# A change to a kernel

A Trainium2 kernel in raw Bass. Each change is traced through the code before it is run; then its result is given, and at the end why.

## The inputs

From the reference program:

~~~python
kernel_name = 'mk_adj_resnorm_d2_adj_r2_402dfb'
_drawn_inputs = setup_inputs
def setup_inputs(seed: int=0):
    np.random.seed(seed)
    _w = jnp.asarray
    def _rec_inputs():
        import jax
        import jax.numpy as jnp
        _gk = jax.random.key(seed)
        x = -0.0005207 + 1.001 * jax.random.normal(jax.random.fold_in(_gk, 1), (8192, 128), jnp.float32)
        _a = jax.random.bernoulli(jax.random.fold_in(_gk, 2), 0.000976562, (8192, 8192))
        _a = jnp.logical_or(_a, jnp.swapaxes(_a, -1, -2))
        _a = jnp.logical_or(_a, jnp.eye(8192, dtype=bool))
        _af = _a.astype(jnp.float32)
        _af = _af * jax.random.uniform(jax.random.fold_in(_gk, 3), (8192, 8192), jnp.float32, 0.05, 1)
        adj = _af
        return (x, adj)
    x, adj = _rec_inputs()
    def _L0_gnn_setup():
        import jax, jax.numpy as jnp
        import numpy as np
        N = 8192
        F_IN = 128
        F_OUT = 128
        key = jax.random.key(seed)
        k1, k2, k3, k4 = jax.random.split(key, 4)
        x = jax.random.normal(k1, (N, F_IN), dtype=jnp.float32)
        adj = jax.random.uniform(k2, (N, N), dtype=jnp.float32)
        bound = 1.0 / np.sqrt(2 * F_IN)
        W = jax.random.uniform(k3, (F_OUT, 2 * F_IN), minval=-bound, maxval=bound, dtype=jnp.float32)
        b = jax.random.uniform(k4, (F_OUT,), minval=-bound, maxval=bound, dtype=jnp.float32)
        return {'x': x, 'adj': adj, 'W': W, 'b': b}
    _L0_gnn_all = _L0_gnn_setup()
    _L0_gnn_in = {k: v for k, v in _L0_gnn_all.items() if k in ('W', 'b')}
    del _L0_gnn_all
    def _L1_gnn_setup():
        import jax, jax.numpy as jnp
        import numpy as np
        N = 4096
        IN_DIM = 128
        OUT_DIM = 128
        EDGE_P = 0.002
        key = jax.random.key(seed)
        k1, k2, k3, k4 = jax.random.split(key, 4)
        H = jax.random.normal(k1, (N, IN_DIM), dtype=jnp.float32)
        A = (jax.random.uniform(k2, (N, N)) < EDGE_P).astype(jnp.float32)
        limit = np.sqrt(6.0 / (IN_DIM + OUT_DIM)).astype(np.float32)
        W = jax.random.uniform(k3, (OUT_DIM, IN_DIM), minval=-limit, maxval=limit, dtype=jnp.float32)
        bound = 1.0 / np.sqrt(IN_DIM)
        b = jax.random.uniform(k4, (OUT_DIM,), minval=-bound, maxval=bound, dtype=jnp.float32)
        return {'H': H, 'A': A, 'W': W, 'b': b}
    _L1_gnn_all = _L1_gnn_setup()
    _L1_gnn_in = {k: v for k, v in _L1_gnn_all.items() if k in ('W', 'b')}
    del _L1_gnn_all
    return {'x': x, 'adj': adj, 'L0_gnn_W': _L0_gnn_in['W'], 'L0_gnn_b': _L0_gnn_in['b'], 'L1_gnn_W': _L1_gnn_in['W'], 'L1_gnn_b': _L1_gnn_in['b']}
def setup_inputs(seed=0):
    import zlib
    import numpy as np
    out = dict(_drawn_inputs(seed))
    spreads = {}
    factors = {}
    for name, (base, spread) in spreads.items():
        noise = np.random.default_rng([zlib.crc32(name.encode()), seed]).standard_normal(out[name].shape)
        drawn = base * np.exp(spread * noise) if base else spread * noise
        out[name] = jnp.asarray(drawn.astype(out[name].dtype))
    for name, factor in factors.items():
        out[name] = (out[name] * factor).astype(out[name].dtype)
    return out
~~~

## The kernel

This version passes the check below.

~~~python
import concourse.bass as bass
from concourse import mybir
from contextlib import ExitStack, nullcontext
P = 128
F = 128
MB = 512
KC = MB // P
SB = 4
RAW = 4
HALF = KC // 2
RING = 4
EPS = 1e-5
TINY = 1.2e-38
def two_layers(nc, tiles, x_t, w0_t, w1_t, b0, b1, eye, out):
    fp32, fp32r = mybir.dt.float32, mybir.dt.float32r
    ALU, ACT = mybir.AluOpType, mybir.ActivationFunctionType
    N = x_t.shape[1]
    NB = N // MB
    NS = NB // SB
    HALVES = 2 * NB
    XLOADS = RAW
    XCOLS = N // XLOADS
    LAST = F - 1
    ROWS1 = [(0, 0, 1), (0, 1, SB), (1, 0, 1), (1, 1, SB)] + [(s, 0, SB) for s in range(2, NS)]
    FIRST = HALVES // 2
    def row_tiles(s):
        return NB + SB * s
    def base1(s):
        return sum(SB * row_tiles(t) for t in range(s))
    def late_rows(s):
        return sum(SB * t for t in range(s))
    def row_halves(s):
        order = [(None, q) for q in range(FIRST)]
        order += [(u, q) for u in range(s) for q in range(2 * SB)]
        order += [(None, q) for q in range(FIRST, HALVES)]
        return [(k, u, q) for k, (u, q) in enumerate(order)]
    def column(q):
        return (q // 2 - SB) % NB
    def releases(s, r):
        return late_rows(s) + r * s + (SB * (s - 1) + r)
    PAIRS = [(0, 1), (1, NB // 2)]
    BASE2 = base1(NS)
    USUAL = dict(add=0, turn=1, low=3, fetch=4, norm=5, scale=7, g=8, round=9, split=10)
    EARLY = dict(add=0, turn=1, fetch=2, norm=2, low=3, g=4, scale=5, round=5, split=6)
    FINISH = dict(add=1, turn=2, relu=6, residual=7, scale=9)
    def pair_halves(first):
        order = [(0, q) for q in range(2 * SB)] + [(1, q) for q in range(2 * SB)]
        if first:
            order = order[:2 * SB - 2] + order[2 * SB:2 * SB + 2] + order[2 * SB - 2:2 * SB] + order[2 * SB + 2:]
        return [(k, row, q) for k, (row, q) in enumerate(order)]
    def finish_steps(first, k, pair):
        steps = []
        for name, after in FINISH.items():
            if first:
                if k == 2 * SB + 2 + after:
                    steps.append((name, 0))
            elif k % (2 * SB) == after % (2 * SB):
                steps.append((name, pair * 2 + k // (2 * SB) - 1 - after // (2 * SB)))
        return steps[::-1]
    LEFT0 = [name for name, after in FINISH.items() if 4 * SB <= 2 * SB + 2 + after and after < 2 * SB]
    LEFT_LAST = [name for name, after in FINISH.items() if after >= 2 * SB]
    def span(eng, lo, hi):
        return nullcontext(lo) if hi - lo == 1 else eng.Fori(lo, hi)
    x1_spill = nc.dram_tensor("x1_spill", (NB, P, KC * F), fp32, kind="Internal").ap()
    low_spill = nc.dram_tensor("low_spill", (NB, P, MB), fp32, kind="Internal").ap()
    out_v = out.rearrange("(i c p) f -> i p c f", c=KC, p=P)
    ctx = ExitStack()
    with ctx:
        def sb(name, shape, dt=fp32):
            return ctx.enter_context(nc.sbuf_tensor(name, shape, dt))
        def pb(name):
            return ctx.enter_context(nc.psum_tensor(name, [P, MB], fp32))
        def sem(name):
            return ctx.enter_context(nc.semaphore(name))
        z_hi = sb("z_hi", [P, NB, KC, F], fp32r)
        z_lo = sb("z_lo", [P, NB, KC, F], fp32r)
        g_hi = sb("g_hi", [P, NB, KC, F], fp32r)
        g_lo = sb("g_lo", [P, NB, KC, F], fp32r)
        raw = sb("raw", [P, RAW, KC * MB])
        a_hi = sb("a_hi", [P, RING, HALF, MB], fp32r)
        a_lo = sb("a_lo", [P, RING, HALF, MB], fp32r)
        acc_t = sb("acc_t", [P, MB])
        feat = sb("feat", [P, KC * F])
        x1 = sb("x1", [P, KC, F])
        h = sb("h", [P, KC, F])
        wide = sb("wide", [P, KC * F])
        low = sb("low", [P, MB])
        ws_t = sb("ws_t", [P, F])
        w1_sb = sb("w1_sb", [P, F])
        ident = sb("ident", [P, P])
        ident_r = sb("ident_r", [P, P], fp32r)
        averager = sb("averager", [P, P])
        not_last = sb("not_last", [P, 1])
        b1_bc = sb("b1_bc", [P, F])
        b0_col = sb("b0_col", [P, 1])
        b0_last = sb("b0_last", [P, 1])
        stats = sb("stats", [P, KC, 6])
        mean_var = sb("mean_var", [P, KC, 2])
        deg = sb("deg", [P, KC])
        deg_pos = sb("deg_pos", [P, KC])
        pow_in = sb("pow_in", [P, 2 * KC])
        pow_out = sb("pow_out", [P, 2 * KC])
        minus_half = sb("minus_half", [P, 2 * KC])
        dinv = sb("dinv", [P, NB * KC])
        wn_t = feat[:, 0:F]
        g_raw = wide[:, :].rearrange("p (c f) -> p c f", c=KC)
        x1_back = z_hi[:, :, :, :].bitcast(fp32)
        low_back = z_lo[:, :, :, :].bitcast(fp32).rearrange("p j c f -> p j (c f)")
        relu_v = feat[:, :].rearrange("p (c f) -> p c f", c=KC)
        acc0 = pb("acc0")
        acc1 = pb("acc1")
        acc2 = pb("acc2")
        ps_tr = pb("ps_tr")
        ps_hw = pb("ps_hw")
        ps_mean = pb("ps_mean")
        ps_late = [pb(f"ps_late{n}") for n in range(2)]
        ps_z = [*ps_late, ps_tr, ps_hw]
        tr_v = ps_tr[:, :].rearrange("p (c f) -> p c f", c=KC)
        hw_v = ps_hw[:, :].rearrange("p (c f) -> p c f", c=KC)
        s_const = sem("const_loaded")
        s_b0 = sem("b0_loaded")
        s_fill = sem("constants_filled")
        s_idr = sem("ident_r_ready")
        s_wnld = sem("wn_loaded")
        s_wn = sem("wn_shifted")
        s_w = sem("weights_shifted")
        s_raw = [sem(f"raw_loaded{n}") for n in range(RAW)]
        s_zp = sem("z_in_psum")
        s_zh = sem("z_hi_ready")
        s_z = sem("z_ready")
        s_hi = sem("a_hi_ready")
        s_lo = sem("a_lo_ready")
        s_used = sem("half_used")
        s_xt = sem("x_t_loaded")
        s_row = sem("layer0_row_done")
        s_ht = sem("h_t_ready")
        s_tr = sem("h_in_psum")
        s_h = sem("h_ready")
        s_stat = sem("stats_ready")
        s_rstd = sem("rstd_ready")
        s_dinv = sem("dinv_ready")
        s_x1 = sem("x1_ready")
        s_x1st = sem("x1_stored")
        s_hw = sem("hw_in_psum")
        s_gr = sem("g_raw_ready")
        s_gh = sem("g_hi_ready")
        s_g = sem("g_ready")
        s_lowown = sem("own_low_copied")
        s_lowsum = sem("late_low_summed")
        s_lateld = sem("late_low_loaded")
        s_latest = sem("late_low_stored")
        s_lowst = sem("low_stored")
        s_back = sem("x1_and_low_back")
        s_wmean = sem("w1_mean_in_psum")
        s_oa = sem("first_half_copied")
        s_ot = sem("acc_t_ready")
        s_relu = sem("relu_ready")
        s_y = sem("y_ready")
        s_x1free = sem("x1_free")
        s_lowfree = sem("low_free")
        s_yfree = sem("y_free")
        s_yst = sem("y_stored")
        s_dve = sem("dve_step")
        s_pool = sem("pool_step")
        s_apart = sem("wait_apart")
        block = ctx.enter_context(nc.Block())
        @block.sync
        def _(sp):
            def load_x(n):
                sp.dma_start(raw[:, n, 0:XCOLS], x_t[:, n * XCOLS:(n + 1) * XCOLS]).then_inc(s_raw[n], 16)
            sp.dma_start(wn_t, w0_t[F:2 * F, :]).then_inc(s_wnld, 16)
            load_x(0)
            sp.dma_start(ws_t[:, :], w0_t[0:F, :]).then_inc(s_const, 16)
            sp.dma_start(w1_sb[:, :], w1_t).then_inc(s_const, 16)
            sp.dma_start(ident[:, :], eye).then_inc(s_const, 16)
            sp.dma_start(b1_bc[:, :], b1.to_broadcast([P, F])).then_inc(s_const, 16)
            sp.dma_start(b0_col[:, :], b0).then_inc(s_const, 16)
            sp.dma_start(b0_last[:, :], b0[LAST:F, :].to_broadcast([P, 1])).then_inc(s_const, 16)
            for n in range(1, XLOADS):
                load_x(n)
            def load(used, n, tile):
                if not (isinstance(used, int) and used == 0):
                    sp.wait_ge(s_lo, 2 * used + 2 * (n - RAW) + 2)
                sp.dma_start(raw[:, n, :], tiles[bass.ds(tile, 1), :, :].rearrange("o p n -> p (o n)")
                             ).then_inc(s_raw[n], 16)
            for n in range(RAW):
                sp.wait_ge(s_zp, (n + 1) * (NB // XLOADS))
                load(0, n, n)
            with sp.Fori(1, SB * NB // RAW) as quad:
                for n in range(RAW):
                    load(quad * RAW, n, quad * RAW + n)
            for s in range(1, NS):
                with sp.Fori(0, SB) as r:
                    used = base1(s) + r * row_tiles(s)
                    row = SB * s + r
                    for k in range(0, row_tiles(s), RAW):
                        late = k // RAW - FIRST // 2 // RAW
                        if late < 0:
                            tile = row * NB + k
                        elif late < s:
                            tile = (SB * late + r) * NB + SB * s
                        else:
                            tile = row * NB + k - RAW * s
                        for n in range(RAW):
                            load(used + k, n, tile + n)
            for k, row, q in pair_halves(True)[::2]:
                used = BASE2 + k // 2
                load(used - used % RAW, used % RAW, row * NB + q // 2)
            with sp.Fori(2, NB) as row:
                for n in range(RAW):
                    load(BASE2 + SB * row, n, row * NB + n)
        @block.scalar
        def _(act):
            act.sem_inc(s_relu, 1)
            for j in range(NB):
                act.wait_ge(s_zp, j + 1)
                nc.scalar.activation(z_hi[:, j, :, 0:LAST],
                                     ps_z[j % len(ps_z)][:, :].rearrange("p (c f) -> p c f", c=KC)[:, :, 0:LAST],
                                     ACT.Copy).then_inc(s_zh, 1)
            act.wait_ge(s_const, 6 * 16)
            nc.scalar.activation(ident_r[:, :], ident[:, :], ACT.Copy).then_inc(s_idr, 1)
            def split(done, t, hh):
                if hh == 0:
                    act.wait_ge(s_raw[t % RAW], (16 // RAW) * done + 16 * (t // RAW + 2))
                q = 2 * done + 2 * t + hh
                if not (isinstance(q, int) and q < RING):
                    act.wait_ge(s_used, q - RING + 1)
                n = (2 * t + hh) % RING
                nc.scalar.activation(a_hi[:, n, :, :],
                                     raw[:, t % RAW, hh * HALF * MB:(hh + 1) * HALF * MB]
                                     .rearrange("p (c m) -> p c m", c=HALF), ACT.Copy).then_inc(s_hi, 1)
            def copy_first(used, row):
                act.wait_ge(s_used, used)
                if not (isinstance(row, int) and row == 0):
                    act.wait_ge(s_hw, row)
                nc.scalar.activation(acc_t[:, :], acc0[:, :], ACT.Identity, bias=b0_col[:, 0:1]
                                     ).then_inc(s_oa, 1)
            def fetch_h(row):
                act.wait_ge(s_tr, row + 1)
                nc.scalar.activation(deg[:, :], tr_v[:, :, LAST], ACT.Copy)
                nc.scalar.activation(h[:, :, 0:LAST], tr_v[:, :, 0:LAST], ACT.Copy).then_inc(s_h, 1)
            def round_g(row):
                act.wait_ge(s_gr, row + 1)
                nc.scalar.activation(g_hi[:, bass.ds(row, 1), :, :].rearrange("p o c f -> p (o c) f"),
                                     g_raw, ACT.Copy).then_inc(s_gh, 1)
            def layer0_steps(when, q, used, low_before, row):
                if q == when["low"] and low_before is not None:
                    act.wait_ge(s_used, used)
                    act.wait_ge(s_lowfree, low_before)
                    nc.scalar.activation(low[:, :], acc1[:, :], ACT.Copy).then_inc(s_lowown, 1)
                if q == when["fetch"]:
                    fetch_h(row)
                if q == when["round"]:
                    round_g(row)
            for s, lo, hi in ROWS1:
                with span(act, lo, hi) as r:
                    row = SB * s + r
                    used = base1(s) + r * row_tiles(s)
                    for k, u, q in row_halves(s):
                        split(used, k // 2, k % 2)
                        if u is None and s + lo > 0:
                            layer0_steps(USUAL, q, 2 * used,
                                         releases(s, r) if SB * s + lo > SB else None, row - 1)
                        if u is None and q == FIRST + 2:
                            copy_first(2 * used + FIRST, row)
            def relu(row):
                act.wait_ge(s_tr, NB + row + 1)
                act.wait_ge(s_stat, NB + row)
                for c in range(KC):
                    last = nc.scalar.activation(relu_v[:, c, :], tr_v[:, c, :], ACT.Relu,
                                                scale=dinv[:, bass.ds(row * KC + c, 1)])
                last.then_inc(s_relu, 1)
            for lo, hi in PAIRS:
                first = lo == 0
                with span(act, lo, hi) as pair:
                    for k, _, _ in pair_halves(first):
                        split(BASE2 + pair * 2 * SB, k // 2, k % 2)
                        if first:
                            layer0_steps(EARLY, k, 2 * BASE2, releases(NS, 0), NB - 1)
                        for name, row in finish_steps(first, k, pair):
                            if name == "relu":
                                relu(row)
                    if first and "relu" in LEFT0:
                        relu(0)
            relu(NB - 1)
        @block.vector
        def _(dve):
            dve.wait_ge(s_wnld, 16)
            nc.vector.tensor_scalar(wn_t[:, 0:LAST], wn_t[:, 0:LAST], wn_t[:, LAST:F], None, ALU.subtract
                                    ).then_inc(s_wn, 1)
            nc.vector.memset(z_hi[:, :, :, LAST:F].bitcast(fp32), 1.0)
            nc.vector.memset(z_lo[:, :, :, LAST:F].bitcast(fp32), 0.0)
            nc.vector.memset(h[:, :, LAST:F], 0.0)
            nc.vector.memset(averager[:, :], 1.0 / F)
            nc.vector.memset(minus_half[:, :], -0.5).then_inc(s_fill, 1)
            for j in range(NB):
                dve.wait_ge(s_zh, j + 1)
                nc.vector.tensor_tensor(z_lo[:, j, :, 0:LAST],
                                        ps_z[j % len(ps_z)][:, :].rearrange("p (c f) -> p c f", c=KC)[:, :, 0:LAST],
                                        z_hi[:, j, :, 0:LAST].bitcast(fp32), ALU.subtract).then_inc(s_z, 1)
            dve.wait_ge(s_const, 6 * 16)
            nc.vector.tensor_scalar(ws_t[:, 0:LAST], ws_t[:, 0:LAST], ws_t[:, LAST:F], None, ALU.subtract)
            nc.vector.tensor_scalar(not_last[:, :], ident[:, LAST:P], -1.0, 1.0, ALU.mult, ALU.add)
            nc.vector.tensor_scalar(b0_col[:, :], b0_col[:, :], b0_last[:, 0:1], None, ALU.subtract
                                    ).then_inc(s_dve, 1)
            dve.wait_ge(s_dve, 1)
            nc.vector.tensor_tensor(b0_col[:, :], b0_col[:, :], ident[:, LAST:P], ALU.add)
            nc.vector.memset(ws_t[:, LAST:F], 0.0).then_inc(s_dve, 1)
            dve.wait_ge(s_dve, 2)
            nc.vector.tensor_tensor(ws_t[:, 0:LAST], ws_t[:, 0:LAST], ident[:, 0:LAST], ALU.add
                                    ).then_inc(s_dve, 1)
            dve.wait_ge(s_dve, 3)
            nc.vector.tensor_scalar(ws_t[:, 0:LAST], ws_t[:, 0:LAST], ident[:, LAST:P], None, ALU.subtract)
            dve.wait_ge(s_wmean, 1)
            nc.vector.tensor_tensor(w1_sb[:, :], w1_sb[:, :], ps_mean[:, 0:F], ALU.subtract).then_inc(s_dve, 1)
            dve.wait_ge(s_dve, 4)
            nc.vector.tensor_scalar(w1_sb[:, :], w1_sb[:, :], not_last[:, 0:1], None, ALU.mult
                                    ).then_inc(s_w, 1)
            def split(done, t, hh):
                dve.wait_ge(s_hi, 2 * done + 2 * t + hh + 1)
                n = (2 * t + hh) % RING
                nc.vector.tensor_tensor(a_lo[:, n, :, :],
                                        raw[:, t % RAW, hh * HALF * MB:(hh + 1) * HALF * MB]
                                        .rearrange("p (c m) -> p c m", c=HALF),
                                        a_hi[:, n, :, :].bitcast(fp32), ALU.subtract).then_inc(s_lo, 1)
            START = 4
            def statistics(filled, count, step):
                dve.wait_ge(filled, count)
                for c in range(KC):
                    last = nc.vector.bn_stats(stats[:, c, :], h[:, c, :])
                last.then_inc(s_dve, 1)
                dve.wait_ge(s_dve, step)
                dve.sem_inc(s_apart, 1)
                for c in range(KC):
                    last = nc.vector.bn_aggr(mean_var[:, c, :], stats[:, c, :])
                last.then_inc(s_stat, 1)
            def normalise(dst, signal, count):
                dve.wait_ge(s_rstd, count)
                for c in range(KC):
                    last = nc.vector.tensor_scalar(dst[:, c, :], h[:, c, :], mean_var[:, c, 0:1],
                                                   pow_out[:, c:c + 1], ALU.subtract, ALU.mult)
                last.then_inc(signal, 1)
            def add_second(row):
                dve.wait_ge(s_row, row + 1)
                dve.wait_ge(s_oa, row + 1)
                nc.vector.tensor_tensor(acc_t[:, :], acc2[:, :], acc_t[:, :], ALU.add).then_inc(s_ht, 1)
            def norm_out(row):
                dve.wait_ge(s_x1free, row + 1)
                normalise(x1, s_x1, row + 1)
            def make_g(row):
                dve.wait_ge(s_hw, row + 1)
                dve.wait_ge(s_rstd, row + 1)
                for c in range(KC):
                    last = nc.vector.scalar_tensor_tensor(g_raw[:, c, :], hw_v[:, c, :], pow_out[:, c:c + 1],
                                                          b1_bc[:, :], ALU.mult, ALU.add)
                last.then_inc(s_dve, 1)
                dve.wait_ge(s_dve, 2 * row + START + 2)
                dve.wait_ge(s_dinv, row + 2)
                nc.vector.tensor_tensor(g_raw, g_raw,
                                        dinv[:, bass.ds(row * KC, KC)].unsqueeze(2).to_broadcast([P, KC, F]),
                                        ALU.mult).then_inc(s_gr, 1)
            def split_g(row):
                dve.wait_ge(s_gh, row + 1)
                nc.vector.tensor_tensor(
                    g_lo[:, bass.ds(row, 1), :, :].rearrange("p o c f -> p (o c) f"), g_raw,
                    g_hi[:, bass.ds(row, 1), :, :].rearrange("p o c f -> p (o c) f").bitcast(fp32),
                    ALU.subtract).then_inc(s_g, 1)
            def layer0_steps(when, q, row):
                if q == when["add"]:
                    add_second(row)
                if q == when["norm"]:
                    statistics(s_h, row + 1, 2 * row + START + 1)
                if q == when["scale"]:
                    norm_out(row)
                if q == when["g"]:
                    make_g(row)
                if q == when["split"]:
                    split_g(row)
            def sum_late(s, r, u, end):
                late = late_rows(s) + r * s + u
                dve.wait_ge(s_used, end)
                if s == 1:
                    dve.wait_ge(s_lowfree, releases(s, r) + 1)
                    nc.vector.tensor_copy(low[:, :], ps_late[u % 2][:, :]).then_inc(s_lowsum, 1)
                else:
                    dve.wait_ge(s_lateld, 16 * (late - SB + 1))
                    nc.vector.tensor_tensor(low[:, :], ps_late[u % 2][:, :], low[:, :], ALU.add
                                            ).then_inc(s_lowsum, 1)
            for s, lo, hi in ROWS1:
                with span(dve, lo, hi) as r:
                    row = SB * s + r
                    used = base1(s) + r * row_tiles(s)
                    for k, u, q in row_halves(s):
                        split(used, k // 2, k % 2)
                        if u is None and s + lo > 0:
                            layer0_steps(USUAL, q, row - 1)
                        if u is not None and u > 0 and q == 2:
                            sum_late(s, r, u - 1, 2 * used + FIRST + 2 * SB * u)
                        if s > 0 and u is None and q == FIRST + 2:
                            sum_late(s, r, s - 1, 2 * used + FIRST + 2 * SB * s)
            START2 = START + 2 * NB
            def add_low(bank, used, row):
                dve.wait_ge(s_used, used)
                dve.wait_ge(s_tr, NB + row)
                before = low[:, :].unsqueeze(1)
                if not (isinstance(row, int) and row == NB - 1):
                    before = low_back[:, bass.ds(row, 1), :]
                nc.vector.tensor_tensor(acc_t[:, :].unsqueeze(1), bank[:, :].unsqueeze(1), before, ALU.add
                                        ).then_inc(s_ot, 1)
            def residual(row):
                dve.wait_ge(s_relu, row + 2)
                from_x1 = x1[:, :, :]
                if not (isinstance(row, int) and row == NB - 1):
                    from_x1 = x1_back[:, bass.ds(row, 1), :, :].rearrange("p o c f -> p (o c) f")
                nc.vector.tensor_tensor(h[:, :, :], relu_v, from_x1, ALU.add).then_inc(s_dve, 1)
                statistics(s_dve, 2 * row + START2 + 1, 2 * row + START2 + 2)
            def finish(row):
                dve.wait_ge(s_yfree, row + 1)
                normalise(g_raw, s_y, NB + row + 1)
            for lo, hi in PAIRS:
                first = lo == 0
                with span(dve, lo, hi) as pair:
                    base = 2 * BASE2 + pair * 4 * SB
                    for k, _, _ in pair_halves(first):
                        split(BASE2 + pair * 2 * SB, k // 2, k % 2)
                        if first:
                            layer0_steps(EARLY, k, NB - 1)
                        for name, row in finish_steps(first, k, pair):
                            if name == "add":
                                if first:
                                    dve.wait_ge(s_back, 2 * 16 * (NB - 1))
                                bank = acc0 if first or k >= 2 * SB else acc1
                                add_low(bank, base + k - FINISH["add"], row)
                            if name == "residual":
                                residual(row)
                            if name == "scale":
                                finish(row)
                    if first and "residual" in LEFT0:
                        residual(0)
                    if first and "scale" in LEFT0:
                        finish(0)
            if "scale" in LEFT_LAST:
                finish(NB - 2)
            dve.wait_ge(s_lowown, NB - SB)
            add_low(acc1, 2 * BASE2 + 2 * SB * NB, NB - 1)
            residual(NB - 1)
            finish(NB - 1)
        @block.gpsimd
        def _(pool):
            for free in (s_dinv, s_x1free, s_lowfree, s_yfree):
                pool.sem_inc(free, 1)
            pool.wait_ge(s_fill, 1)
            def row_of(t, row):
                return t[bass.ds(row, 1), :, :].rearrange("o p n -> p (o n)")
            def powers1(row):
                pool.wait_ge(s_stat, row + 1)
                pool.sem_inc(s_apart, 1)
                nc.gpsimd.tensor_scalar(pow_in[:, 0:KC], mean_var[:, :, 1], EPS, None, ALU.add)
                nc.gpsimd.tensor_scalar(deg_pos[:, :], deg[:, :], 0.0, None, ALU.is_gt)
                nc.gpsimd.tensor_scalar(pow_in[:, KC:2 * KC], deg[:, :], TINY, None, ALU.max
                                        ).then_inc(s_pool, 1)
                pool.wait_ge(s_pool, row + 1)
                nc.gpsimd.tensor_tensor(pow_out[:, :], pow_in[:, :], minus_half[:, :], ALU.pow
                                        ).then_inc(s_rstd, 1)
                pool.wait_ge(s_rstd, row + 1)
                nc.gpsimd.tensor_tensor(dinv[:, bass.ds(row * KC, KC)], pow_out[:, KC:2 * KC], deg_pos[:, :],
                                        ALU.mult).then_inc(s_dinv, 1)
            def powers2(row):
                pool.wait_ge(s_stat, NB + row + 1)
                pool.sem_inc(s_apart, 1)
                nc.gpsimd.tensor_scalar(pow_in[:, 0:KC], mean_var[:, :, 1], EPS, None, ALU.add
                                        ).then_inc(s_pool, 1)
                pool.wait_ge(s_pool, NB + row + 1)
                nc.gpsimd.tensor_tensor(pow_out[:, 0:KC], pow_in[:, 0:KC], minus_half[:, 0:KC], ALU.pow
                                        ).then_inc(s_rstd, 1)
            def landed(stored, free, n):
                pool.wait_ge(stored, 16 * (n + 1))
                pool.sem_inc(free, 1)
            def store_x1(row):
                pool.wait_ge(s_x1, row + 1)
                pool.sem_inc(s_apart, 1)
                pool.dma_start(row_of(x1_spill, row), x1[:, :, :].rearrange("p c f -> p (c f)")
                               ).then_inc(s_x1st, 16)
            def load_xt(row):
                pool.wait_ge(s_g, row)
                pool.sem_inc(s_apart, 1)
                pool.dma_start(wide[:, :], x_t[:, bass.ds(row * MB, MB)]).then_inc(s_xt, 16)
            def store_own(row):
                pool.wait_ge(s_lowown, row - SB + 1)
                pool.sem_inc(s_apart, 1)
                pool.dma_start(row_of(low_spill, row), low[:, :]).then_inc(s_lowst, 16)
                landed(s_lowst, s_lowfree, row - SB)
            def late(s, r, u):
                n = late_rows(s) + r * s + u
                if s > 1:
                    pool.dma_start(low[:, :], row_of(low_spill, SB * u + r)).then_inc(s_lateld, 16)
                pool.wait_ge(s_lowsum, n + 1)
                pool.sem_inc(s_apart, 1)
                pool.dma_start(row_of(low_spill, SB * u + r), low[:, :]).then_inc(s_latest, 16)
                landed(s_latest, s_lowfree, n)
            def bring_back(columns, used):
                for n, j in enumerate(columns):
                    if j == NB - 1:
                        continue
                    pool.wait_ge(s_used, used + 2 * n + 2)
                    pool.dma_start(x1_back[:, j, :, :].rearrange("p c f -> p (c f)"), x1_spill[j, :, :]
                                   ).then_inc(s_back, 16)
                    pool.dma_start(low_back[:, j, :], low_spill[j, :, :]).then_inc(s_back, 16)
            for s, lo, hi in ROWS1[:-1] + [(NS - 1, 0, SB - 1), (NS - 1, SB - 1, SB)]:
                with span(pool, lo, hi) as r:
                    row = SB * s + r
                    bringing = lo == SB - 1 and s == NS - 1
                    used = 2 * base1(NS - 1) + 2 * (SB - 1) * row_tiles(NS - 1)
                    if s + lo > 0:
                        powers1(row - 1)
                        store_x1(row - 1)
                    if s * SB + lo > SB:
                        store_own(row - 1)
                    if s + lo > 0:
                        landed(s_x1st, s_x1free, row - 1)
                    load_xt(row)
                    if bringing:
                        bring_back([column(q) for q in range(0, 2 * SB, 2)], used)
                    for u in range(s):
                        late(s, r, u)
                    if bringing:
                        bring_back([column(q) for q in range(2 * SB, FIRST, 2)], used + 2 * SB)
                        bring_back([column(q) for q in range(FIRST, HALVES, 2)],
                                   used + FIRST + 2 * SB * (NS - 1))
            powers1(NB - 1)
            def store_y(row):
                pool.wait_ge(s_y, row + 1)
                pool.sem_inc(s_apart, 1)
                pool.dma_start(out_v[bass.ds(row, 1), :, :, :].rearrange("o p c f -> p (o c) f"), g_raw
                               ).then_inc(s_yst, 16)
            with pool.Fori(0, NB - 1) as row:
                powers2(row)
                store_y(row)
                landed(s_yst, s_yfree, row)
            powers2(NB - 1)
            store_y(NB - 1)
            landed(s_yst, s_yfree, NB - 1)
        @block.tensor
        def _(pe):
            pe.wait_ge(s_wn, 1)
            for j in range(NB):
                n = j // (NB // XLOADS)
                if j % (NB // XLOADS) == 0:
                    pe.wait_ge(s_raw[n], 16)
                if j >= len(ps_z):
                    pe.wait_ge(s_z, j - len(ps_z) + 1)
                for c in range(KC):
                    k0 = (j * KC + c) * P - n * XCOLS
                    last = nc.tensor.matmul(ps_z[j % len(ps_z)][:, c * F:(c + 1) * F], raw[:, n, k0:k0 + P], wn_t,
                                            start=True, stop=True)
                last.then_inc(s_zp, 1)
            pe.wait_ge(s_const, 6 * 16)
            pe.wait_ge(s_fill, 1)
            nc.tensor.matmul(ps_mean[:, 0:F], averager[:, :], w1_sb[:, :], start=True, stop=True
                             ).then_inc(s_wmean, 1)
            def high(acc, n, w, first):
                for c in range(HALF):
                    for k, part in enumerate((w[1], w[0])):
                        nc.tensor.matmul(acc[:, :], part[:, c, :], a_hi[:, n, c, :],
                                         start=first and c + k == 0, stop=False)
            def low_part(acc, n, w, final):
                for c in range(HALF):
                    last = nc.tensor.matmul(acc[:, :], w[0][:, c, :], a_lo[:, n, c, :], start=False,
                                            stop=final and c == HALF - 1)
                return last
            def chunks(hi, lo, j, hh):
                return [t[:, j, hh * HALF:(hh + 1) * HALF, :] for t in (hi, lo)]
            def add_x(row):
                pe.wait_ge(s_w, 1)
                pe.wait_ge(s_xt, 16 * (row + 1))
                nc.tensor.matmul(acc2[:, :], ws_t[:, :], wide[:, :], start=False, stop=True
                                 ).then_inc(s_row, 1)
            def transpose_h(row):
                pe.wait_ge(s_ht, row + 1)
                pe.wait_ge(s_dinv, row + 1)
                for c in range(KC):
                    last = nc.tensor.transpose(ps_tr[:, c * P:(c + 1) * P], acc_t[:, c * P:(c + 1) * P],
                                               ident[:, :])
                last.then_inc(s_tr, 1)
            def project_h(row):
                for c in range(KC):
                    last = nc.tensor.matmul(ps_hw[:, c * F:(c + 1) * F], acc_t[:, c * P:(c + 1) * P],
                                            w1_sb[:, :], start=True, stop=True)
                last.then_inc(s_hw, 1)
            def layer0_steps(when, q, row):
                if q == when["turn"]:
                    transpose_h(row)
                    project_h(row)
            for s, lo, hi in ROWS1:
                with span(pe, lo, hi) as r:
                    row = SB * s + r
                    used = 2 * base1(s) + 2 * row_tiles(s) * r
                    if s + lo == 0:
                        pe.wait_ge(s_z, NB)
                    for k, u, q in row_halves(s):
                        n = k % RING
                        if u is not None:
                            bank = ps_late[u % 2]
                            g = chunks(g_hi, g_lo, SB * (s - 1) + q // 2, q % 2)
                            if u == 0 and q == 0:
                                pe.wait_ge(s_g, SB * s)
                            if q == 0 and SB * s + lo > SB:
                                pe.wait_ge(s_lowsum, late_rows(s) + r * s + max(u - 1, 0))
                            pe.wait_ge(s_hi, used + k + 1)
                            high(bank, n, g, q == 0)
                            pe.wait_ge(s_lo, used + k + 1)
                            low_part(bank, n, g, q == 2 * SB - 1).then_inc(s_used, 1)
                            continue
                        j = column(q)
                        bank = acc0 if q < FIRST else acc2
                        final = q == HALVES - 1
                        if q == 0 and s + lo > 0:
                            pe.wait_ge(s_oa, row)
                        if q == FIRST and s + lo > 0:
                            pe.wait_ge(s_ht, row)
                        z = chunks(z_hi, z_lo, j, q % 2)
                        pe.wait_ge(s_hi, used + k + 1)
                        high(bank, n, z, q % FIRST == 0)
                        pe.wait_ge(s_lo, used + k + 1)
                        last = low_part(bank, n, z, q == FIRST - 1)
                        if j < SB * s:
                            if final:
                                add_x(row)
                            g = chunks(g_hi, g_lo, j, q % 2)
                            if j == 0 and q % 2 == 0:
                                pe.wait_ge(s_g, SB * s - 1)
                                pe.wait_ge(s_lowown, row - SB)
                            if j == SB * s - 1 and q % 2 == 0:
                                pe.wait_ge(s_g, SB * s)
                            high(acc1, n, g, j == 0 and q % 2 == 0)
                            last = low_part(acc1, n, g, j == SB * s - 1 and q % 2 == 1)
                        last.then_inc(s_used, 1)
                        if final and j >= SB * s:
                            add_x(row)
                        if s + lo > 0:
                            layer0_steps(USUAL, q, row - 1)
            def transpose_ag(row):
                pe.wait_ge(s_ot, row + 1)
                pe.wait_ge(s_relu, row + 1)
                for c in range(KC):
                    ps = ps_tr[:, c * P:(c + 1) * P]
                    nc.tensor.matmul(ps, acc_t[:, c * P:(c + 1) * P], ident[:, :], start=True, stop=False)
                    for g in (g_lo, g_hi):
                        last = nc.tensor.matmul(ps, ident_r[:, :],
                                                g[:, bass.ds(row, 1), c, :].rearrange("p o f -> p (o f)"),
                                                start=False, stop=g is g_hi)
                last.then_inc(s_tr, 1)
            for lo, hi in PAIRS:
                first = lo == 0
                with span(pe, lo, hi) as pair:
                    for k, second, q in pair_halves(first):
                        row = pair * 2 + second
                        bank = acc1 if second else acc0
                        half = 2 * BASE2 + pair * 4 * SB + k
                        if q == 0 and not first:
                            pe.wait_ge(s_ot, row - 1)
                        elif q == 0 and second:
                            pe.wait_ge(s_lowown, NB - SB)
                        elif q == 0:
                            pe.wait_ge(s_oa, NB)
                        if first and not second and q == 2 * SB - 2:
                            pe.wait_ge(s_g, NB)
                        g = chunks(g_hi, g_lo, NB - SB + q // 2, q % 2)
                        pe.wait_ge(s_hi, half + 1)
                        high(bank, k % RING, g, q == 0)
                        pe.wait_ge(s_lo, half + 1)
                        low_part(bank, k % RING, g, q == 2 * SB - 1).then_inc(s_used, 1)
                        if first:
                            layer0_steps(EARLY, k, NB - 1)
                        for name, row in finish_steps(first, k, pair):
                            if name == "turn":
                                transpose_ag(row)
            transpose_ag(NB - 1)
def kernel(x, adj, L0_gnn_W, L0_gnn_b, L1_gnn_W, L1_gnn_b):
    import numpy as np
    import concourse.bacc as bacc
    from concourse.bass_utils import run_bass_kernel_spmd
    x, adj, w0, w1, b0, b1 = (np.asarray(a) for a in (x, adj, L0_gnn_W, L1_gnn_W, L0_gnn_b, L1_gnn_b))
    n, nb = x.shape[0], x.shape[0] // MB
    tiles = adj.reshape(nb, MB, nb, KC, P).transpose(0, 2, 4, 3, 1)
    tiles = np.roll(tiles, SB, axis=1)
    arrays = {
        "tiles": np.ascontiguousarray(tiles).reshape(nb * nb, P, KC * MB),
        "x_t": np.ascontiguousarray(x.T),
        "w0_t": np.ascontiguousarray(w0.T),
        "w1_t": np.ascontiguousarray(w1.T),
        "b0": np.ascontiguousarray(b0.reshape(F, 1)),
        "b1": np.ascontiguousarray(b1.reshape(1, F)),
        "eye": np.eye(P, dtype=np.float32),
    }
    nc = bacc.Bacc("TRN2", target_bir_lowering=False, num_devices=1)
    fp32 = mybir.dt.float32
    args = [nc.dram_tensor(name, a.shape, fp32, kind="ExternalInput").ap() for name, a in arrays.items()]
    out = nc.dram_tensor("out", (n, F), fp32, kind="ExternalOutput").ap()
    two_layers(nc, *args, out)
    result = run_bass_kernel_spmd(nc, [arrays], core_ids=[0])
    return result.results[0]["out"]
~~~

## The check

Each version is built for the chip and then run in the instruction-level simulator with its race detector on. The run must end, and the outputs must be finite and agree with the reference within bounds. A version can fail by a data race, a semaphore race, a deadlock, NaN or inf, wrong values, a read of memory that it has not written, or a refusal by the build. The simulator fills memory that was never written with NaN and refuses most reads of bytes that still belong to an earlier tile. The race detector takes semaphore waits and drains, with what follows from them, as order. Queue order serves between TensorE's matmuls and transposes, except in the row-tile case below; on another engine it does not order a compute instruction's write after an earlier compute instruction's read, whatever the distance. It also counts as data races, when nothing orders them, two engines on one PSUM bank and 32-partition quadrant, reads included; two matmuls from different row tiles of one tiling mode into one bank and quadrant; and two Pool instructions in which different Q7 cores both read or both write the same 16 partitions, the cores being counted from each operand's start partition. A wait on an engine's compute instruction covers its earlier compute instructions. Most reads of SBUF or PSUM bytes last written under another tensor's name are refused, padding included.

## Change 1, to the kernel above

~~~diff
--- before.py
+++ after.py
@@ -42,7 +42,7 @@
     BASE2 = base1(NS)
     USUAL = dict(add=0, turn=1, low=3, fetch=4, norm=5, scale=7, g=8, round=9, split=10)
     EARLY = dict(add=0, turn=1, fetch=2, norm=2, low=3, g=4, scale=5, round=5, split=6)
-    FINISH = dict(add=1, turn=2, relu=6, residual=7, scale=9)
+    FINISH = dict(add=2, turn=3, relu=7, residual=8, scale=10)
     def pair_halves(first):
         order = [(0, q) for q in range(2 * SB)] + [(1, q) for q in range(2 * SB)]
         if first:
~~~

### Trace

1. The diff has one hunk. `FINISH` goes from add=1, turn=2, relu=6, residual=7, scale=9 to 2, 3, 7, 8, 10. It moves the layer 1 finish steps on ACT, DVE and PE. It touches acc0, acc1, `acc_t`, ps_tr, `feat`, `h`, `g_raw`, and s_used, s_ot, s_tr, s_relu, s_stat, s_rstd, s_y. Through `LEFT0` and `LEFT_LAST` it also decides which leftovers are emitted. No shape or operand changes.

2. Constants: N=8192, NB=16, NS=4, 2*SB=8. PAIRS is (0,1) and (1,8), so pairs run 0..7 with k 0..15.

3. Add in the first pair: `k == 2 * SB + 2 + after` gives k=12, with wait `base + k - FINISH["add"]` = base+10. The interleaved order is row 0 q0..5, row 1 q0..1, row 0 q6..7, so row 0 ends after 10 halves. The count covers exactly its last matmul. In later pairs, k=2 waits base+0 for acc1 (previous odd row) and k=10 waits base+8 for acc0 (even row). Both are exact, and `bank` picks acc0 for k>=8.

4. Can PE overwrite a bank before the later add reads it? Pair 1, k=8 starts row 3 in acc1 behind `pe.wait_ge(s_ot, row - 1)` = 2. The second s_ot is add(1), emitted by DVE at k=2 of pair 1. Pair 2, k=0 starts row 4 in acc0 behind s_ot>=3, from add(2) at k=10 of pair 1. These close without a cycle: DVE reaches the adds before the splits PE needs next.

5. Turn: PE at k=3 needs s_ot from DVE's k=2 and s_relu of the preceding row. ACT emits relu at k=7 and waits for s_tr from k=3. ACT can run at most four halves ahead, by `q - RING + 1`, and PE does not need half 8 to issue the k=3 turn. This stays live.

6. Relu: in the first pair it would be k=17, outside 0..15. `LEFT0` tests 16 <= 17 and 7 < 8, so relu(0) follows the first pair. Later, k=7 gives row 2p-1 and k=15 gives row 2p. Pair 7 therefore does rows 13 and 14, and `relu(NB - 1)` does 15. All rows are present.

7. Residual: in the first pair it would be k=18. `LEFT0` needs after < 8, and 8 fails, so nothing is emitted there. In later pairs, `k % 8 == 8 % 8` gives k=0 and k=8, with row = 2p + k//8 - 1 - 1. Pair 1 does rows 0 and 1, pair 4 does 6 and 7, pair 7 does 12 and 13. Is row 14 picked up afterwards? `LEFT_LAST` now contains both residual and scale, but the DVE tail has only `if "scale" in LEFT_LAST: finish(NB - 2)`, then add_low, `residual(NB - 1)` and `finish(NB - 1)`. No line calls residual(14). Previously residual was 7, so pair 7 at k=15 did row 14.

8. Scale: 10 gives k=2 and k=10, rows 2p-2 and 2p-1. Pair 7 finishes 12 and 13, and finish(14) comes from the tail. At those k, the reversed step list puts scale ahead of add, which conflicts with nothing. Row 0 has residual at pair 1 k=0 and scale at k=2, in the right order, before residual(1) at k=8 rewrites `h` and `mean_var`.

9. Consequence at the tail. s_stat holds 16 from layer 0 plus 14 from residual(0..13), 30 in all. finish(14) first waits s_yfree>=15: initial 1 plus stores of rows 0..13, met. Then `normalise(g_raw, s_y, NB + row + 1)` waits s_rstd>=31. s_rstd stands at 16+14=30. Its next increment is in `powers2(14)`, behind `pool.wait_ge(s_stat, NB + row + 1)` = 31. The only remaining s_stat increment is in residual(15), later in DVE's own queue. DVE waits for Pool and Pool for DVE.

10. Can another engine free it? ACT's relu(15) waits s_tr>=32. PE's transpose_ag(15) waits s_ot>=16, which the add_low behind finish(14) would give. ACT and PE therefore stop too, and nothing else raises s_stat or s_rstd.

11. Does a race come earlier? relu(row) overwrites `feat` only after s_stat>=NB+row, which follows residual(row-1). ps_tr is rewritten by turn(row) only after s_relu>=row+1, so after relu(row-1). `acc_t` is rewritten only after s_tr>=NB+row. finish writes `g_raw` after s_yfree. The value waits kept their form, so the shifted rows remain ordered.

12. The missing residual(14) makes a circular wait on every schedule, and no earlier fault was found. The forecast is a deadlock between DVE and Pool near the end of layer 1.

Verdict before the run: it deadlocks (chance of passing: 2 in 100).

### Result

The version deadlocked.

~~~text
DeadlockException: Deadlock detected!
simulate(): machine quiescent with 9 timeline(s) still parked — deadlock:
  Core 0: DVE waits for PL, PL waits for DVE.
  The program has branches, so an instruction said to be still to come may never run.
  Core 0: DVE is stuck at I-3917 (TensorScalarPtr, kernel.py:340): rstd_ready (Sem123) is 30 and must be >= 31. PL I-4369 (TensorTensor, kernel.py:474) adds 1 on each pass of its loop, and PL is stuck in that loop at I-4366; 1 more instruction would add to it.
  Core 0: PL is stuck at I-4366 (EventSemaphore, just before kernel.py:471): stats_ready (Sem122) is 30 and must be >= 31. DVE I-3937 (BNStatsAggregate, kernel.py:335) would add 1, but comes 15 instructions after I-3917, where DVE is stuck.
  Core 0: ACT is stuck at I-2410 (EventSemaphore, just before kernel.py:270): h_in_psum (Sem120) is 31 and must be >= 32. PE I-7765 (Matmult, kernel.py:649) would add 1, but comes 12 instructions after I-7753, where PE is stuck.
  Core 0: SP is stuck at I-7778 (EventSemaphore): barrier_Pool_Activation_PE_DVE_SP_release (Sem97) is 0 and must be >= 1. PL I-7781 (EventSemaphore) would add 4, but comes 20 instructions after I-4366, where PL is stuck.
  Core 0: PE is stuck at I-7753 (EventSemaphore, just before kernel.py:647): acc_t_ready (Sem139) is 15 and must be 
~~~

## Trying a fix

Steps 7 and 9 found this: with residual=8, no line calls residual(14). `finish(NB - 2)` therefore parks DVE at rstd_ready 30, needing 31, while Pool's `powers2(14)` waits for stats_ready 31; the remaining BNStatsAggregate lies behind DVE. The tail must supply that residual first.

~~~diff
--- before.py
+++ after.py
@@ -440,4 +440,6 @@
                     if first and "scale" in LEFT0:
                         finish(0)
+            if "residual" in LEFT_LAST:
+                residual(NB - 2)
             if "scale" in LEFT_LAST:
                 finish(NB - 2)
~~~

After pair 7, s_relu is 16, which meets residual(14)'s wait. It raises s_stat to 31, so Pool lifts s_rstd to 31 and finish(14) proceeds; ACT's relu(15) also gets its count. The s_dve targets stay consecutive. Rewriting `h` follows finish(13) through add_low(14), the turn and relu(14). The remaining risk is an ordering fault that the deadlock hid; the recounted waits show none. Chance of passing: 93 in 100.

The patched version passed the check.

The run confirms that one `residual(NB - 2)` ahead of `finish(NB - 2)` removes the deadlock, and that the shifted rows end without a detected race and with values in bounds; the patched version was not run on a chip. The patch cures the fault and keeps all five new offsets. Row 14's residual lies behind the last pair's splits, where the offset 7 also put it. Lowering `residual` below 8 would also cover row 14, but takes back part of the change and was not run.

## Why change 1 failed

The deciding rule comes from the code: every row needs one emitted residual. Before the change, the offset 7 stayed below the modulus `2 * SB`, so k=15 of pair 7 ran row 14 and the `LEFT0` test ran row 0; the tail needed no residual by name but that of row 15. A chip would hang too, because the waits are unsatisfiable; the Trainium skill's page on debugging hangs lists an unsatisfiable set of semaphore waits as a cause.

The trace in hindsight. Step 7 decided it by listing the rows that `residual` covers and finding that the tail picks up only scale. Steps 9 and 10 gave the counts that the message prints. The deadlocked run settled the liveness doubts of steps 4 and 5, since the machine stopped only at the tail. The patched version, which keeps the same offsets and passed with the race detector on, bears out in simulation the absence of races that step 11 argues.

To carry over. When an offset in a software-pipelined step table changes, list the rows each step covers in the first pair, the last pair and the leftover code, especially where the offset reaches the modulus and the tail handles steps by name.
